# Factorization-machine kernel: last batch chunk split into three parts, and the closing arithmetic folded into one in-place product and one reduction

A Trainium2 kernel in raw Bass, reviewed for correctness before it was run.

## The reference

~~~python
import numpy as np
import jax
import jax.numpy as jnp
def _softmax(x, axis=-1):
    return jax.nn.softmax(x, axis=axis)
def _gelu(x):
    return jax.nn.gelu(x, approximate=True)
def _silu(x):
    return jax.nn.silu(x)
def _sigmoid(x):
    return jax.nn.sigmoid(x)
def _layernorm(x, axis=-1, eps=1e-05):
    m = jnp.mean(x, axis=axis, keepdims=True)
    v = jnp.var(x, axis=axis, keepdims=True)
    return (x - m) / jnp.sqrt(v + eps)
def _scatter_add(tgt, idx, src, axis=0):
    return tgt.at[idx].add(src)
def _segment_sum(src, seg, n):
    return jax.ops.segment_sum(src, seg, n)
kernel_name = 'mk_rec_standalone_d1_rec_r8_c3920b'
def setup_inputs(seed: int=0):
    np.random.seed(seed)
    _w = jnp.asarray
    def _rec_inputs():
        import jax
        import jax.numpy as jnp
        _rk = jax.random.key(seed)
        r_x0 = jax.random.randint(jax.random.fold_in(_rk, 1), (1024, 12500), 0, 2, jnp.int32)
        return r_x0
    r_x0 = _rec_inputs()
    def _L0_rec_setup():
        import jax, jax.numpy as jnp
        import numpy as np
        FIELD_DIMS = 12500
        FACTORS = 16
        BATCH = 1024
        key = jax.random.key(seed)
        k1, k2 = jax.random.split(key)
        x0 = jax.random.randint(k1, (BATCH, FIELD_DIMS), 0, 2, dtype=jnp.int32)
        W = jax.random.normal(k2, (FIELD_DIMS, FACTORS), dtype=jnp.float32) * 0.05
        return {'x0': x0, 'W': W}
    _L0_rec_all = _L0_rec_setup()
    _L0_rec_in = {k: v for k, v in _L0_rec_all.items() if k in ('W',)}
    del _L0_rec_all
    return {'r_x0': r_x0, 'L0_rec_W': _L0_rec_in['W']}
def reference(r_x0, L0_rec_W):
    import jax
    import jax.numpy as jnp
    def _L0_rec_ref(x0, W):
        import jax, jax.numpy as jnp
        import numpy as np
        FIELD_DIMS = 12500
        FACTORS = 16
        BATCH = 1024
        m = (x0 > 0).astype(W.dtype)
        s = m @ W
        q = m @ jnp.sum(W * W, axis=-1)
        return 0.5 * (jnp.sum(s * s, axis=-1) - q)
    y = _L0_rec_ref(r_x0, L0_rec_W)
    return y
_drawn_inputs = setup_inputs
def setup_inputs(seed=0):
    import zlib
    import numpy as np
    out = dict(_drawn_inputs(seed))
    spreads = {}
    factors = {}
    for name, (base, spread) in spreads.items():
        noise = np.random.default_rng([zlib.crc32(name.encode()), seed]).standard_normal(out[name].shape)
        drawn = base * np.exp(spread * noise) if base else spread * noise
        out[name] = jnp.asarray(drawn.astype(out[name].dtype))
    for name, factor in factors.items():
        out[name] = (out[name] * factor).astype(out[name].dtype)
    return out
~~~

## The kernel before

This version passed the check below.

~~~python
from contextlib import ExitStack
import concourse.bass as bass
from concourse import mybir
ALU = mybir.AluOpType
AX_X = mybir.AxisListType.X
F32 = mybir.dt.float32
BF16 = mybir.dt.bfloat16
I32 = mybir.dt.int32
P = 128
GROUP = 4
SLOTS = 4
ROUND = GROUP * SLOTS
PARTS = 3
def build(nc: bass.Bass, xT: bass.AP, W: bass.AP, out: bass.AP):
    FIELDS, BATCH = xT.shape
    FACTORS = W.shape[1]
    COLS = FACTORS + 1
    TILES = BATCH // P
    CHUNKS = FIELDS // P
    REST = FIELDS - CHUNKS * P
    WHOLE = CHUNKS * P
    ROUNDS = CHUNKS // ROUND
    LAST_ROUND = (ROUNDS - 1) * ROUND
    assert CHUNKS == ROUNDS * ROUND + 1 and ROUNDS >= 3 and 0 < REST < P and BATCH % P == 0
    x_rows = xT[0:WHOLE, :].rearrange("(p c) b -> p c b", c=CHUNKS)
    w_rows = W[0:WHOLE, :].rearrange("(p c) f -> p c f", c=CHUNKS)
    PIECES = [(0, 2), (2, 1), (3, 1)]
    BATCH_PARTS = [(0, TILES // 2), (TILES // 2, TILES - TILES // 2)]
    with ExitStack() as ctx:
        def sb(name, shape, dt):
            return ctx.enter_context(nc.sbuf_tensor(name, shape, dt))
        def sem(name):
            return ctx.enter_context(nc.semaphore(name))
        x_ring = sb("x_ring", [P, SLOTS, GROUP, BATCH], I32)
        x_edge = sb("x_edge", [P, BATCH], I32)
        masks = sb("masks", [P, SLOTS, GROUP, BATCH], BF16)
        mask_rest = sb("mask_rest", [P, BATCH], BF16)
        w = sb("w", [P, CHUNKS + 1, FACTORS], F32)
        w_left = sb("w_left", [P, CHUNKS + 1, FACTORS], F32)
        w_sq = sb("w_sq", [P, CHUNKS + 1, FACTORS], F32)
        q = sb("q", [P, CHUNKS + 1], F32)
        q_half = sb("q_half", [P, CHUNKS + 1], F32)
        q_left = sb("q_left", [P, CHUNKS + 1], F32)
        wq_parts = sb("wq_parts", [P, CHUNKS + 1, PARTS, COLS], BF16)
        sums = sb("sums", [P, TILES, COLS], F32)
        sums_sq = sb("sums_sq", [P, TILES, FACTORS], F32)
        sq_total = sb("sq_total", [P, TILES], F32)
        y = sb("y", [P, TILES], F32)
        acc = ctx.enter_context(nc.psum_tensor("acc", [P, TILES, 512], F32))
        w_zeroed = sem("w_zeroed")
        w_loaded = sem("w_loaded")
        w_squared = sem("w_squared")
        x_loaded = [sem(f"x_loaded{s}") for s in range(SLOTS)]
        piece_loaded = [sem(f"piece_loaded{n}") for n in range(len(PIECES))]
        rest_loaded = sem("rest_loaded")
        last_loaded = [sem(f"last_loaded{n}") for n in range(len(BATCH_PARTS))]
        prep_done = sem("prep_done")
        mask_ready = sem("mask_ready")
        group_used = sem("group_used")
        acc_done = sem("acc_done")
        close_done = sem("close_done")
        out_stored = sem("out_stored")
        PREP_STEPS = 10
        CLOSE_STEPS = len(BATCH_PARTS) + 3
        def masks_up_to(chunk):
            return chunk + 2
        block = ctx.enter_context(nc.Block())
        @block.sync
        def _(sp):
            sp.dma_start(w[:, 0:CHUNKS, :], w_rows).then_inc(w_loaded, 16)
            sp.dma_start(x_edge[0:REST, :], xT[WHOLE:FIELDS, :]).then_inc(rest_loaded, 16)
            for s in range(SLOTS):
                sp.dma_start(x_ring[:, s, :, :],
                             x_rows[:, s * GROUP:(s + 1) * GROUP, :]).then_inc(x_loaded[s], 16)
            with sp.Fori(ROUND, LAST_ROUND, ROUND) as first:
                for s in range(SLOTS):
                    sp.wait_ge(mask_ready, first + (masks_up_to((s + 1) * GROUP - 1) - ROUND))
                    sp.dma_start(x_ring[:, s, :, :],
                                 x_rows[:, bass.ds(first + s * GROUP, GROUP), :]).then_inc(x_loaded[s], 16)
            for s in range(SLOTS - 1):
                sp.wait_ge(mask_ready, masks_up_to(LAST_ROUND - ROUND + (s + 1) * GROUP - 1))
                c = LAST_ROUND + s * GROUP
                sp.dma_start(x_ring[:, s, :, :], x_rows[:, c:c + GROUP, :]).then_inc(x_loaded[s], 16)
            sp.wait_ge(mask_ready, masks_up_to(LAST_ROUND - 1))
            for n, (a, k) in enumerate(PIECES):
                c = LAST_ROUND + (SLOTS - 1) * GROUP + a
                sp.dma_start(x_ring[:, SLOTS - 1, a:a + k, :],
                             x_rows[:, c:c + k, :]).then_inc(piece_loaded[n], 16)
            for n, (j, k) in enumerate(BATCH_PARTS):
                sp.dma_start(x_edge[:, j * P:(j + k) * P],
                             x_rows[:, CHUNKS - 1, j * P:(j + k) * P]).then_inc(last_loaded[n], 16)
            sp.wait_ge(close_done, CLOSE_STEPS)
            sp.dma_start(out, y[:, :]).then_inc(out_stored, 16)
            sp.wait_ge(out_stored, 16)
        @block.scalar
        def _(act):
            act.wait_ge(w_zeroed, 1)
            act.dma_start(w[0:REST, CHUNKS, :], W[WHOLE:FIELDS, :]).then_inc(w_loaded, 16)
        @block.gpsimd
        def _(pool):
            nc.gpsimd.memset(w[:, CHUNKS, :], 0.0).then_inc(w_zeroed, 1)
            pool.wait_ge(w_loaded, 32)
            nc.gpsimd.tensor_tensor(w_sq[:, :, :], w[:, :, :], w[:, :, :], ALU.mult).then_inc(w_squared, 1)
        @block.vector
        def _(dve):
            def w_part(t):
                return wq_parts[:, :, t, 0:FACTORS]
            def q_part(t):
                return wq_parts[:, :, t, FACTORS]
            dve.wait_ge(w_loaded, 32)
            nc.vector.tensor_copy(w_part(0), w[:, :, :]).then_inc(prep_done, 1)
            dve.wait_ge(prep_done, 1)
            nc.vector.tensor_tensor(w_left[:, :, :], w[:, :, :], w_part(0), ALU.subtract).then_inc(prep_done, 1)
            dve.wait_ge(prep_done, 2)
            nc.vector.tensor_copy(w_part(1), w_left[:, :, :]).then_inc(prep_done, 1)
            dve.wait_ge(prep_done, 3)
            nc.vector.tensor_tensor(w_part(2), w_left[:, :, :], w_part(1), ALU.subtract).then_inc(prep_done, 1)
            dve.wait_ge(w_squared, 1)
            nc.vector.tensor_reduce(q[:, :], w_sq[:, :, :], AX_X, ALU.add).then_inc(prep_done, 1)
            dve.wait_ge(prep_done, 5)
            nc.vector.tensor_scalar(q_half[:, :], q[:, :], 0.5, None, ALU.mult).then_inc(prep_done, 1)
            dve.wait_ge(prep_done, 6)
            nc.vector.tensor_copy(q_part(0), q_half[:, :]).then_inc(prep_done, 1)
            dve.wait_ge(prep_done, 7)
            nc.vector.tensor_tensor(q_left[:, :], q_half[:, :], q_part(0), ALU.subtract).then_inc(prep_done, 1)
            dve.wait_ge(prep_done, 8)
            nc.vector.tensor_copy(q_part(1), q_left[:, :]).then_inc(prep_done, 1)
            dve.wait_ge(prep_done, 9)
            nc.vector.tensor_tensor(q_part(2), q_left[:, :], q_part(1), ALU.subtract).then_inc(prep_done, 1)
            def make_mask(dst, src):
                nc.vector.tensor_scalar(dst, src, 0.0, None, ALU.is_gt).then_inc(mask_ready, 1)
            def ring_masks(s, a, k):
                for c in range(a, a + k):
                    make_mask(masks[:, s, c, :], x_ring[:, s, c, :])
            dve.wait_ge(rest_loaded, 16)
            make_mask(mask_rest[0:REST, :], x_edge[0:REST, :])
            for s in range(SLOTS):
                dve.wait_ge(x_loaded[s], 16)
                ring_masks(s, 0, GROUP)
            with dve.Fori(1, ROUNDS - 1) as turn:
                for s in range(SLOTS):
                    dve.wait_ge(x_loaded[s], (turn + 1) * 16)
                    dve.wait_ge(group_used, turn * SLOTS + (s + 1 - SLOTS))
                    ring_masks(s, 0, GROUP)
            for s in range(SLOTS - 1):
                dve.wait_ge(x_loaded[s], ROUNDS * 16)
                dve.wait_ge(group_used, (ROUNDS - 2) * SLOTS + s + 1)
                ring_masks(s, 0, GROUP)
            dve.wait_ge(group_used, (ROUNDS - 1) * SLOTS)
            for n, (a, k) in enumerate(PIECES):
                dve.wait_ge(piece_loaded[n], 16)
                ring_masks(SLOTS - 1, a, k)
            dve.wait_ge(group_used, (ROUNDS - 1) * SLOTS + 1)
            for n, (j, k) in enumerate(BATCH_PARTS):
                dve.wait_ge(last_loaded[n], 16)
                make_mask(masks[:, 0, 0, j * P:(j + k) * P], x_edge[:, j * P:(j + k) * P])
            for n, (j, k) in enumerate(BATCH_PARTS):
                dve.wait_ge(acc_done, n + 1)
                nc.vector.tensor_reduce(
                    sums[:, j:j + k, :],
                    acc[:, j:j + k, 0:PARTS * COLS].rearrange("p j (t f) -> p j f t", t=PARTS),
                    AX_X, ALU.add).then_inc(close_done, 1)
            dve.wait_ge(close_done, len(BATCH_PARTS))
            nc.vector.tensor_tensor(sums_sq[:, :, :], sums[:, :, 0:FACTORS], sums[:, :, 0:FACTORS],
                                    ALU.mult).then_inc(close_done, 1)
            dve.wait_ge(close_done, len(BATCH_PARTS) + 1)
            nc.vector.tensor_reduce(sq_total[:, :], sums_sq[:, :, :], AX_X, ALU.add).then_inc(close_done, 1)
            dve.wait_ge(close_done, len(BATCH_PARTS) + 2)
            nc.vector.scalar_tensor_tensor(out=y[:, :], in0=sq_total[:, :], scalar=0.5,
                                           in1=sums[:, :, FACTORS], op0=ALU.mult,
                                           op1=ALU.subtract).then_inc(close_done, 1)
        @block.tensor
        def _(pe):
            def products(mask, weights, start=False, stop=False, tiles=range(TILES)):
                for j in tiles:
                    last = nc.tensor.matmul(acc[:, j, 0:PARTS * COLS], mask[:, j * P:(j + 1) * P], weights,
                                            start=start, stop=stop, skip_group_check=True)
                return last
            def weights_of(chunk):
                return wq_parts[:, bass.ds(chunk, 1), :, :].rearrange("p c t f -> p (c t f)")
            pe.wait_ge(prep_done, PREP_STEPS)
            pe.wait_ge(mask_ready, 1)
            products(mask_rest[0:REST, :],
                     wq_parts[0:REST, CHUNKS, :, :].rearrange("p t f -> p (t f)"), start=True)
            with pe.Fori(0, LAST_ROUND, ROUND) as first:
                for s in range(SLOTS):
                    for c in range(GROUP):
                        n = s * GROUP + c
                        pe.wait_ge(mask_ready, first + masks_up_to(n))
                        last = products(masks[:, s, c, :], weights_of(first + n))
                    last.then_inc(group_used, 1)
            for s in range(SLOTS):
                for c in range(GROUP):
                    n = LAST_ROUND + s * GROUP + c
                    pe.wait_ge(mask_ready, masks_up_to(n))
                    last = products(masks[:, s, c, :], weights_of(n))
                last.then_inc(group_used, 1)
            for n, (j, k) in enumerate(BATCH_PARTS):
                pe.wait_ge(mask_ready, masks_up_to(CHUNKS - 1) + n)
                products(masks[:, 0, 0, :], weights_of(CHUNKS - 1), stop=True,
                         tiles=range(j, j + k)).then_inc(acc_done, 1)
def kernel(r_x0, L0_rec_W):
    import numpy as np
    import concourse.bacc as bacc
    from concourse.bass_utils import run_bass_kernel_spmd
    xT = np.ascontiguousarray(np.asarray(r_x0).T)
    W = np.ascontiguousarray(np.asarray(L0_rec_W))
    batch = xT.shape[1]
    nc = bacc.Bacc("TRN2", target_bir_lowering=False, num_devices=1)
    xT_dram = nc.dram_tensor("xT_dram", xT.shape, I32, kind="ExternalInput").ap()
    W_dram = nc.dram_tensor("W_dram", W.shape, F32, kind="ExternalInput").ap()
    out_dram = nc.dram_tensor("out_dram", (P, batch // P), F32, kind="ExternalOutput").ap()
    build(nc, xT_dram, W_dram, out_dram)
    r = run_bass_kernel_spmd(nc, [{"xT_dram": xT, "W_dram": W}], core_ids=[0])
    return np.ascontiguousarray(r.results[0]["out_dram"].T).reshape(batch)
~~~

## The change

The tail after the last field chunk is shortened. That chunk's batch columns now arrive in three parts of four, two and two tiles, so less mask, matmul and evacuation work is left after the final transfer. The weight column that holds the squared-norm term is scaled by -0.5 instead of 0.5, so the closing needs only `0.5*s*s` written in place over the factor columns of `sums` and one reduction over all 17 columns into `y`. Two scratch buffers and one dependent Vector step go away.

~~~diff
--- before.py
+++ after.py
@@ -24,9 +24,9 @@
     assert CHUNKS == ROUNDS * ROUND + 1 and ROUNDS >= 3 and 0 < REST < P and BATCH % P == 0
     x_rows = xT[0:WHOLE, :].rearrange("(p c) b -> p c b", c=CHUNKS)
     w_rows = W[0:WHOLE, :].rearrange("(p c) f -> p c f", c=CHUNKS)
     PIECES = [(0, 2), (2, 1), (3, 1)]
-    BATCH_PARTS = [(0, TILES // 2), (TILES // 2, TILES - TILES // 2)]
+    BATCH_PARTS = [(0, TILES // 2), (TILES // 2, TILES // 4), (TILES * 3 // 4, TILES // 4)]
     with ExitStack() as ctx:
         def sb(name, shape, dt):
             return ctx.enter_context(nc.sbuf_tensor(name, shape, dt))
         def sem(name):
@@ -42,10 +42,8 @@
         q_half = sb("q_half", [P, CHUNKS + 1], F32)
         q_left = sb("q_left", [P, CHUNKS + 1], F32)
         wq_parts = sb("wq_parts", [P, CHUNKS + 1, PARTS, COLS], BF16)
         sums = sb("sums", [P, TILES, COLS], F32)
-        sums_sq = sb("sums_sq", [P, TILES, FACTORS], F32)
-        sq_total = sb("sq_total", [P, TILES], F32)
         y = sb("y", [P, TILES], F32)
         acc = ctx.enter_context(nc.psum_tensor("acc", [P, TILES, 512], F32))
         w_zeroed = sem("w_zeroed")
         w_loaded = sem("w_loaded")
@@ -60,9 +58,9 @@
         acc_done = sem("acc_done")
         close_done = sem("close_done")
         out_stored = sem("out_stored")
         PREP_STEPS = 10
-        CLOSE_STEPS = len(BATCH_PARTS) + 3
+        CLOSE_STEPS = len(BATCH_PARTS) + 2
         def masks_up_to(chunk):
             return chunk + 2
         block = ctx.enter_context(nc.Block())
         @block.sync
@@ -117,9 +115,9 @@
             nc.vector.tensor_tensor(w_part(2), w_left[:, :, :], w_part(1), ALU.subtract).then_inc(prep_done, 1)
             dve.wait_ge(w_squared, 1)
             nc.vector.tensor_reduce(q[:, :], w_sq[:, :, :], AX_X, ALU.add).then_inc(prep_done, 1)
             dve.wait_ge(prep_done, 5)
-            nc.vector.tensor_scalar(q_half[:, :], q[:, :], 0.5, None, ALU.mult).then_inc(prep_done, 1)
+            nc.vector.tensor_scalar(q_half[:, :], q[:, :], -0.5, None, ALU.mult).then_inc(prep_done, 1)
             dve.wait_ge(prep_done, 6)
             nc.vector.tensor_copy(q_part(0), q_half[:, :]).then_inc(prep_done, 1)
             dve.wait_ge(prep_done, 7)
             nc.vector.tensor_tensor(q_left[:, :], q_half[:, :], q_part(0), ALU.subtract).then_inc(prep_done, 1)
@@ -160,16 +158,13 @@
                     sums[:, j:j + k, :],
                     acc[:, j:j + k, 0:PARTS * COLS].rearrange("p j (t f) -> p j f t", t=PARTS),
                     AX_X, ALU.add).then_inc(close_done, 1)
             dve.wait_ge(close_done, len(BATCH_PARTS))
-            nc.vector.tensor_tensor(sums_sq[:, :, :], sums[:, :, 0:FACTORS], sums[:, :, 0:FACTORS],
-                                    ALU.mult).then_inc(close_done, 1)
+            nc.vector.scalar_tensor_tensor(out=sums[:, :, 0:FACTORS], in0=sums[:, :, 0:FACTORS], scalar=0.5,
+                                           in1=sums[:, :, 0:FACTORS], op0=ALU.mult,
+                                           op1=ALU.mult).then_inc(close_done, 1)
             dve.wait_ge(close_done, len(BATCH_PARTS) + 1)
-            nc.vector.tensor_reduce(sq_total[:, :], sums_sq[:, :, :], AX_X, ALU.add).then_inc(close_done, 1)
-            dve.wait_ge(close_done, len(BATCH_PARTS) + 2)
-            nc.vector.scalar_tensor_tensor(out=y[:, :], in0=sq_total[:, :], scalar=0.5,
-                                           in1=sums[:, :, FACTORS], op0=ALU.mult,
-                                           op1=ALU.subtract).then_inc(close_done, 1)
+            nc.vector.tensor_reduce(y[:, :], sums[:, :, :], AX_X, ALU.add).then_inc(close_done, 1)
         @block.tensor
         def _(pe):
             def products(mask, weights, start=False, stop=False, tiles=range(TILES)):
                 for j in tiles:
~~~

## The check

The check is the build for the chip, then a run in the instruction-level simulator with its race detector on. The run must end, and the outputs must be finite and agree with the reference within bounds. The ways it can end:

A. it passes
B. a data race: two accesses to the same memory (SBUF, PSUM or DRAM) that nothing orders, a PSUM bank conflict among them
C. a semaphore race: a wait that different increments can meet, or an increment or clear that is not ordered with a wait and can change what the wait sees
D. deadlock or hang: instructions wait on each other for ever, whether the build finds the cycle, the simulator stops, or the run times out
E. NaN or inf turns up in an output or on the way
F. wrong values: finite, but they differ from the reference by more than the check allows
G. a read of memory that was never written or still holds another tile's data, or an access out of bounds
H. the build refuses the kernel: no space, an operand or instruction that the hardware rules do not allow, or a check of the builder such as low-precision accumulation
I. the chip stops the program with an error

## The review, before the run

Sizes first. FIELDS = 12500 gives CHUNKS = 97, REST = 84, ROUNDS = 6, LAST_ROUND = 80 and TILES = 8. `BATCH_PARTS` becomes (0,4), (4,2), (6,2). These parts cover tiles 0 to 7 once each, with no gap or overlap.

**`close_done`, the count most changed.** The Vector engine now increments it three times in the loop over `BATCH_PARTS`, once for the `scalar_tensor_tensor` and once for the final `tensor_reduce`, which makes five. `CLOSE_STEPS = len(BATCH_PARTS) + 2` is 5, so the output DMA waits for the last instruction and cannot hang. The in-place product waits for 3 and the reduction waits for 4. Each same-engine read-after-write on `sums` therefore has a semaphore wait. Only Vector increments this semaphore, so no other increment can meet a wait.

**`mask_ready`.** One rest mask and 96 ring masks give 97, and the three part masks give 98, 99 and 100. The Tensor engine waits for `masks_up_to(CHUNKS - 1) + n`, which is 98, 99 and 100 for n = 0, 1, 2. The count and the order match.

**`acc_done`.** There is one increment per part, on the last matmul of the part, and matmuls finish in program order. Vector waits for n + 1 with n up to 2, so three increments meet three waits.

**`last_loaded`.** The list is built from `len(BATCH_PARTS)`, so there are three semaphores, each with one DMA of 16 and one wait for 16.

**`x_edge` reuse.** The last-chunk DMAs overwrite the REST rows after `sp.wait_ge(mask_ready, masks_up_to(LAST_ROUND - 1))`, which is 81. The rest mask was increment 1, so its read is finished. The three DMAs write disjoint columns, and each mask reads only the columns its own semaphore covers.

**`masks[:, 0, 0, :]` reuse.** Vector waits for `group_used` of 21. That is 20 from the first five rounds plus slot 0 of the last round, the final earlier reader. While Tensor reads the columns of one part, Vector writes other columns.

**PSUM.** `acc` is `[P, TILES, 512]` in fp32, so each tile owns one 2 KiB bank. Vector may reduce banks 0–3 while Tensor writes 4–5 or 6–7, and banks 4–5 while Tensor writes 6–7. No bank is shared at the same time. The start flags on the rest matmuls are untouched.

**In-place `scalar_tensor_tensor`.** This place deserves the least trust. Output, `in0` and `in1` are all `sums[:, :, 0:FACTORS]`, fp32, shape [128, 8, 16] with row step 17. The overlap is exact, element onto the same element. The Trainium skill page "VectorE: DVE Perf Modes" ties the overlap hazard to the two-port modes of single-source operations; this instruction has two tensor inputs and fp32 data, so one ascending stream is expected. Two free dimensions should fit the operand pattern, although the earlier use had only one, which leaves a little doubt about the build. All operands start at partition 0, so no quadrant rule is touched.

**Algebra.** `q_half` is -0.5·q, and its three bf16 parts sum to it just as well with the sign flipped. Column 16 of `sums` is then -0.5·(m·q). Columns 0–15 become (0.5·s)·s, and column 16 is outside the in-place write. Their sum is 0.5·Σs² − 0.5·(m·q), which is the reference.

**Numerics.** Each of the two terms is about 125 and they nearly cancel. The halving is exact, and the reduction adds about the same fp32 rounding as the old order, roughly 1e-5 absolute. The former version had the same cancellation and passed.

**Uninitialised reads and leftovers.** All 17 columns of all 8 tiles of `sums` are written by the three part reductions before use. `sums_sq` and `sq_total` have no remaining reference. SBUF use falls and there is one more semaphore. `PREP_STEPS` still matches the ten preparation increments.

Chances: A 94%, B 1%, C 0.5%, D 0.5%, E 0.5%, F 1.5%, G 0.5%, H 1.2%, I 0.3%.

Forecast: A.

## The result

The version passed the check.

## Which parts matter

Each of these was run through the same check:

- the change without its part at lines 28 to 28 (from `BATCH_PARTS = [(0, TILES // 2), (TILES // 2, TILES - TILES // 2)]`) of the kernel before: passed the check
- the change without its part at lines 121 to 121 (from `nc.vector.tensor_scalar(q_half[:, :], q[:, :], 0.5, None, ALU.mult).th`) of the kernel before: gave wrong values ("output 0 (1024,): relative error 6.215e+00 (under 2e-2 is asked for); farthest at (924,): 230.90908813476562 for -26.697357177734375")

## Why

The result is a pass, and one left-out run decides the central point.

**The sign of the weight column.** The new closing has no subtraction. `nc.vector.tensor_reduce(y[:, :], sums[:, :, :], AX_X, ALU.add)` adds all 17 columns, so column 16 must already hold minus half of m·q. The `-0.5` in the `q_half` line supplies that.

With that part left out, the check gave wrong values: 230.909 where -26.697 was expected at (924,). The gap is about 257.61. With only the sign wrong it is the whole of m·q for that sample, which the inputs put near 250 (about 6,250 active fields times 16 · 0.05²). Half of it is 128.8, added instead of subtracted, and 0.5·Σs² is about 102.1. The figures fit a sign error and nothing else is needed to explain them. A sign change commutes with the three-part bf16 split, so `q_part(0)` to `q_part(2)` carry the negative value as well as they carried the positive one.

**The in-place product.** `scalar_tensor_tensor` reads and writes `sums[:, :, 0:FACTORS]`, the same elements in the same order, so each result replaces only its own inputs. Column 16 lies outside the slice. Had the slice been all 17 columns, the q term would have been squared (not run).

The product starts after `dve.wait_ge(close_done, len(BATCH_PARTS))`, which is 3, when all three part reductions have finished. The reduction into `y` waits for 4.

**The closing count.** There are three part reductions, one product and one final reduction, five increments in all, and `CLOSE_STEPS = len(BATCH_PARTS) + 2` is 5. Kept at `+ 3`, the sync engine's `sp.wait_ge(close_done, CLOSE_STEPS)` would ask for 6, and no increment follows in the code: a hang (not run). One too low, and the store could read `y` before the reduction had written it (not run).

**The three-way split.** With TILES = 8 the parts are tiles 0–3, 4–5 and 6–7. The semaphores in `last_loaded`, the loops and the closing waits all take their length from `BATCH_PARTS`. The run with the old two-way split also passed, so the split is not needed for correct values, and the counts follow either length.

The three last masks are `mask_ready` increments 98, 99 and 100, and the Tensor engine waits for `masks_up_to(CHUNKS - 1) + n`, the same three numbers. `acc_done` gets one increment per part.

**PSUM during the close.** `acc` is `[P, TILES, 512]` in fp32, one 2 KiB bank per tile. The parts divide by tile, so Vector reading one part and Tensor writing the next never share a bank. A split inside a tile could have put both engines in one bank at once (not run).

**Reused buffers.** The last-chunk DMAs into `x_edge` come after a wait for 81 masks, while the rest mask was the first. The part masks in `masks[:, 0, 0, :]` come after `group_used` reaches 21, past the last round's use of slot 0. The change touches neither line.

**What is not settled.** The split's arithmetic fits eight tiles, but of the batch size the assert checks only `BATCH % P == 0`. With TILES = 6 the parts would be (0, 3), (3, 1) and (4, 1), and tile 5 would be left out (not run). No run shows how much error margin the pass had, or whether the change made the kernel faster.

## On a chip

The check compares values and ordering in the simulator, so the time saved by the smaller last part is unmeasured. The Trainium skill page "DMA: Bandwidth & Descriptors" gives each transfer a nearly constant cost of about 2 µs, so a third small DMA need not be a gain. Nothing shown measures the in-place `scalar_tensor_tensor` on silicon.

## The review in hindsight

The forecast of A was right. The deciding step was the algebra: "Column 16 of `sums` is then -0.5·(m·q). Columns 0–15 become (0.5·s)·s, and column 16 is outside the in-place write." The run without the `-0.5` part bears this out, since its error at (924,) fits the full m·q. The review's estimate of about 125 for each term also fits the 102.1 and 128.8 that those figures give.

The count of five `close_done` increments against `CLOSE_STEPS` closed the hang suspicion with numbers, and the passing run with the two-way split agrees that the waits scale with the list.

One limit is real but small. "These parts cover tiles 0 to 7 once each" holds for TILES = 8, and the review did not say that `TILES // 4` and `TILES * 3 // 4` need a tile count divisible by 4, which the assert does not require. The figure of "roughly 1e-5 absolute" for rounding is an estimate that no run shows.

## What to carry to other kernels

When a subtraction is folded into a plain sum, find the place where the sign now enters and treat the two edits as one: with only the sign edit missing, this kernel was off by the whole of m·q. When closing steps are removed, recount every increment of the step semaphore against each wait. For an in-place update, check that the written slice leaves out the columns that carry something else.
